# Thresholded score mixing, layer norm, shared expert and top-2 expert mixture

A Trainium2 kernel in raw Bass, and a series of changes to it. Each change is traced through the code, then its result is given.

The kernel handles four batches of 512 rows: scores are formed on the tensor queue, a per-row threshold is searched by the vector and scalar queues, masked scores are added into the rows, and a layer norm follows. The normalised rows feed a shared expert and then, in blocks of 128 rows, the top two of eight routed experts. Weights arrive as fp32 in staging space, partly inside unused columns of `W`, and are split into fp16 high and low parts that the tensor queue multiplies into PSUM banks. The buffer `sgt` has two alternating halves, used for row sums and squares and for the shared expert's gate. Ordering between queues is explicit: instructions increment named semaphores on completion and queues wait with `wait_ge`.

## The inputs

The reference program's inputs, by name, type and shape:

~~~text
x: float32 [4, 512, 512]
ctx_512: float32 [4, 512, 128]
L0_xattn_Wq: float32 [128, 128]
L0_xattn_Wk: float32 [128, 128]
L0_xattn_gamma_raw: float32 []
L0_ffn_router_w: float32 [8, 512]
L0_ffn_gate_w: float32 [8, 512, 352]
L0_ffn_up_w: float32 [8, 512, 352]
L0_ffn_down_w: float32 [8, 352, 512]
L0_ffn_s_gate_w: float32 [512, 704]
L0_ffn_s_gate_b: float32 [704]
L0_ffn_s_up_w: float32 [512, 704]
L0_ffn_s_up_b: float32 [704]
L0_ffn_s_down_w: float32 [704, 512]
L0_ffn_s_down_b: float32 [512]
~~~

## The kernel

This version passes the check below. Parts that the changes do not touch are left out, as marked.

~~~python
from contextlib import ExitStack
import concourse.bass as bass
from concourse import mybir
F32 = mybir.dt.float32
F16 = mybir.dt.float16
I32 = mybir.dt.int32
U32 = mybir.dt.uint32
ALU = mybir.AluOpType
ACT = mybir.ActivationFunctionType
AX = mybir.AxisListType
P = 128
NB, S, D = 4, 512, 512
TB = S // P
NT = NB * TB
T = NB * S
C = 128
KD = D // P
E, TOPK = 8, 2
I = 352
SI = 704
HEADS = 4
EPS = 1e-5
KTH = int(S * 0.3)
WIN = 8
MIDDLE = KTH - WIN / 2 - 0.5
PROBES = 4
MAX_ACT_TILES = 3
START_Z = 0.52
SLOPE = 185.0
UNIT = 2.0 ** -10
WIDE = 9.0e-4
HALF_BITS = 0x1FBD1DF5
XS, WS, HS = 16.0, 64.0, 4.0
XW = XS * WS
HW = HS * WS
DOWN_ROWS = [0, 128, I - P]
DOWN_ZERO = [0, 0, 2 * P - (I - P)]
SH_ROWS = [0, 128, 256, 384, 512, SI - P]
SH_TAIL = SI - 5 * P
SH_ZERO = [0, 0, 0, 0, 0, P - SH_TAIL]
DC, SC = len(DOWN_ROWS), len(SH_ROWS)
GU = 2 * I
GU_HI, GU_LO = 0, KD * GU
DN_HI, DN_LO = 2 * KD * GU, 2 * KD * GU + DC * D
EW = DN_LO + DC * D
SH = (E - 2) * EW
SG_HI, SG_LO = SH, SH + KD * 2 * SI
SD_HI, SD_LO = SH + 2 * KD * 2 * SI, SH + 2 * KD * 2 * SI + SC * D
BLOCKS = T * TOPK // P + E - 1
SURE = 33
HEAD_BLOCKS = 21
GROUP = 8
TABLE_AT = {3: (0, 8), 4: (8, 16), 5: (16, 2 * NT)}
PLACES = 4
AT_BANK = [2, 3, 0, 1]
CONTEXT_AT, PROJ_AT = 2, 3
DUMMY = T
BCOLS = BLOCKS + BLOCKS % 2
ROW = 2 * D + 4
# ... lines 60 to 75 left out
UNITS = weight_units()
EARLY = 2 * KD
PER_EXPERT = KD + DC
RANKED = EARLY + SC
SECOND = RANKED + PER_EXPERT
LATE = RANKED + (E - 2) * PER_EXPERT
LAST = LATE + PER_EXPERT
def act_tiles(b):
    return MAX_ACT_TILES if b == 1 else 2
def counts_before(b):
    return PROBES * sum(act_tiles(i) for i in range(b))
SUMMED = 2
X_STEPS = 2 * TB + 1
PE_LOWS = range(KD, 2 * KD)
LOW_PARTS = 2 * len(PE_LOWS)
def lows_done(n):
    return n - len(PE_LOWS)
FIRST_AT = [0, 2, 2, 2, 1, 1]
FIRST_LOW = [0, 0, 2, 2, 0, 2]
SECOND_AT = [2, 2, 0, 0]
BLOCK_AT = [2, 3, 3] + [2] * (HEAD_BLOCKS - 3)
AHEAD = sum(FIRST_AT) - PER_EXPERT
assert sum(FIRST_LOW) + 1 == PER_EXPERT
assert AHEAD + sum(SECOND_AT) + sum(BLOCK_AT) == len(UNITS) - SECOND
assert all(AHEAD + sum(SECOND_AT) + sum(BLOCK_AT[:4 * r - 1]) >= PER_EXPERT * r for r in range(1, E))
def place_of(n):
    return (n - RANKED) % PLACES
def stage_counts():
    at, out = [0] * PLACES, []
    for n, (src, *_) in enumerate(UNITS):
        if n < RANKED:
            out.append(16 * len(src))
        else:
            at[place_of(n)] += 16 * len(src)
            out.append(at[place_of(n)])
    return out
STAGED = stage_counts()
def build(nc, x, ctx_in, wq, wk, gamma, router, gate, up, down, s_gate, s_gate_b, s_up, s_up_b, s_down, s_down_b,
          out, xn_dram):
    es = ExitStack()
    def sb(name, shape, dt=F32):
        return es.enter_context(nc.sbuf_tensor(name, shape, dt))
    def sem(name):
        return es.enter_context(nc.semaphore(name))
    def staged(n):
        cols = UNITS[n][3]
        if n < RANKED:
            at = 3 * EW + 2 * SI * n
            return W[:, at:at + 2 * cols].bitcast(F32), d_early[n]
        place = place_of(n)
        if place < 2:
            return stage[:, place, 0:cols], d_stage[place]
        return simf[:, (place - 2) * SI:(place - 2) * SI + cols], d_stage[place]
    dram = {"gate": gate, "up": up, "down": down, "s_gate": s_gate, "s_up": s_up, "s_down": s_down}
    W = sb("W", [P, E * EW], F16)
# ... lines 131 to 197 left out
    def rv(at, n):
        return rt[:, at:at + n]
# ... lines 200 to 248 left out
    bank = [es.enter_context(nc.psum_tensor(f"bank{i}", [P, 512], F32)) for i in range(8)]
# ... lines 250 to 299 left out
    s_key = sem("s_key")
    s_order = sem("s_order")
    s_whi = sem("s_whi")
    s_wloD = sem("s_wloD")
    s_lowps = sem("s_lowps")
    s_wloA = sem("s_wloA")
    s_cnt = sem("s_cnt")
    s_probe = sem("s_probe")
    s_xnD = sem("s_xnD")
    s_nrm = sem("s_nrm")
    s_xhi = sem("s_xhi")
    s_x2hi = sem("s_x2hi")
    s_top2 = sem("s_top2")
# ... lines 313 to 337 left out
    N_CONST = 12
# ... lines 339 to 414 left out
    def _(pool):
        chain = [0]
        def link(ins):
            chain[0] += 1
            ins.then_inc(s_pool, 1)
            pool.wait_ge(s_pool, chain[0])
# ... lines 421 to 425 left out
        pool.tensor_copy(ident16[:, :], ident[:, :]).then_inc(s_const, 1)
        pool.iota(rank8[:, :], [[1, 8]], base=1, channel_multiplier=0, allow_small_or_imprecise_dtypes=True).then_inc(s_const, 1)
        pool.memset(pw[:, 1, :], -0.5)
        for b in range(2):
# ... lines 430 to 432 left out
        last.then_inc(s_const, 1)
        pool.wait_ge(s_const, 4)
        pool.memset(tail_lo[0:P - SH_TAIL, :], 0.0)
        link(pool.memset(hS[0:P - SH_TAIL, 1, SC - 1, :], 0.0))
        link(pool.memset(hS[32:33, 1, SC - 1, :], 1.0))
        pool.memset(hS[0:1, 1, SC - 1, :], 1.0).then_inc(s_const, 1)
        def power(n):
            pool.wait_ge(s_var, n + 1)
            pool.tensor_tensor(rstd[:, :], pw[:, 0, :], pw[:, 1, :], ALU.pow).then_inc(s_rstd, 1)
        def add_shared(b, t, src):
            g = TB * b + t
            pool.wait_ge(s_y, g + 1)
            pool.wait_ge(d_x1, 16 * TB * (b + 1))
            pool.dma_start(out[g * P:(g + 1) * P, :], src, accum_op=ALU.add).then_inc(d_y[t], 16)
        def routing_constants():
            link(pool.memset(upper, 1.0))
# ... lines 449 to 451 left out
            pool.wait_ge(s_A, NT)
            pool.iota(io8, [[1, E]], base=0, channel_multiplier=0, allow_small_or_imprecise_dtypes=True).then_inc(s_const, 1)
            pool.iota(k128, [[P, 16]], base=0, channel_multiplier=0, allow_small_or_imprecise_dtypes=True).then_inc(s_const, 1)
            pool.iota(iota, [[1, P]], base=0, channel_multiplier=0, allow_small_or_imprecise_dtypes=True).then_inc(s_const, 1)
            pool.iota(tokn.rearrange("p (g k) -> p g k", k=2), [[P, NT], [0, 2]], base=1, channel_multiplier=1, allow_small_or_imprecise_dtypes=True).then_inc(s_const, 1)
            pool.iota(dumf, [[0, 1]], base=DUMMY + 1, channel_multiplier=1, allow_small_or_imprecise_dtypes=True).then_inc(s_const, 1)
            pool.wait_ge(s_badr, NB)
            pool.wait_ge(s_const, N_CONST - 3)
            pool.tensor_copy(iota16, iota).then_inc(s_const, 1)
        for b in range(NB):
            power(2 * b)
            pool.wait_ge(s_bad, b + 1)
            pool.partition_all_reduce(bad[:, 1:2], bad[:, 0:1], P, bass.bass_isa.ReduceOp.max).then_inc(s_badr, 1)
            power(2 * b + 1)
            if b == NB - 1:
                routing_constants()
            if b:
                for t in range(TB):
                    add_shared(b - 1, t, ys[:, t, :])
        def gather(j, p):
            link2(pool.tensor_copy(gidx[:, p:p + 1], idx[:, bass.ds(j, 1)]), s_gi, j + 1)
            pool.indirect_dma_start(out=xrow[p][:, :], out_offset=None, in_=xn_dram,
                                    in_offset=bass.IndirectOffsetOnAxis(ap=gidx[:, p:p + 1], axis=0)).then_inc(d_xg[p], 16)
        def scatter(j, m, p):
# ... lines 476 to 483 left out
            pool.indirect_dma_start(out=out, out_offset=bass.IndirectOffsetOnAxis(ap=sidx[:, p:p + 1], axis=0),
                                    in_=y2[:, p, :], in_offset=None, compute_op=ALU.add).then_inc(d_sc[p], 16)
        def link2(ins, s, v):
            ins.then_inc(s, 1)
# ... lines 488 to 499 left out
        gather(2, 0)
        def step(j, m, p, fetch=True, alone=False, ends=False):
            if fetch:
                pool.wait_ge(s_x2, j + 2)
# ... lines 504 to 508 left out
        def close(j):
            scatter(j, j // 2, j % 2)
        def finish(j):
            for i in range(2):
                pool.wait_ge(d_sc[i], 16 * ((j + 2 - i) // 2))
                pool.wait_ge(d_xg[i], 16 * ((min(j + 3, BLOCKS - 1) + 2 - i) // 2))
        run_blocks(pool, used, step, close, finish)
    @block.scalar
    def _(act):
        loads = iter(range(EARLY, len(UNITS)))
        def split_hi(n):
            src, hi, lo, cols, zero = UNITS[n]
            if n == LATE:
                act.wait_ge(s_gu, NB * SC)
            if n == LAST:
                act.wait_ge(s_yps, NT)
            place, loaded = staged(n)
            act.wait_ge(loaded, STAGED[n])
            act.activation(W[:, hi:hi + cols], place, ACT.Copy, scale=WS).then_inc(s_whi, 1)
        def split_some(k):
            for _ in range(k):
                split_hi(next(loads))
        act.wait_ge(s_wT, 1)
        act.activation(wqk[:, :], bank[0][:, 0:C], ACT.Copy).then_inc(s_wTc, 1)
        def early_hi(n):
            src, hi, lo, cols, zero = UNITS[n]
            place, loaded = staged(n)
            act.wait_ge(loaded, STAGED[n])
            act.activation(W[:, hi:hi + cols], place, ACT.Copy, scale=WS).then_inc(s_ehi, 1)
        def round_low(f):
            act.wait_ge(s_lowps, f + 1)
            lo = UNITS[PE_LOWS[f // 2]][2] + (f % 2) * (SI // 2)
            act.activation(W[:, lo:lo + SI // 2], bank[4 + f % 4][:, 0:SI // 2], ACT.Copy, scale=WS).then_inc(s_wloA, 1)
        def small_inputs():
            act.wait_ge(s_wT, 2)
            act.activation(rwT[:, :, 0:E], bank[2][:, 0:KD * E].rearrange("p (c e) -> p c e", c=KD), ACT.Copy, scale=WS).then_inc(s_wTc, 1)
            act.wait_ge(d_in, 16 * (3 + 2 * SC))
            act.wait_ge(s_const, 5)
            act.activation(tail_lo[0:1, :], ysh[0:1, 1, :], ACT.Copy, scale=HW).then_inc(s_wTc, 1)
            act.activation(gam[:, 1:2], gam[:, 0:1], ACT.Sigmoid).then_inc(s_gam, 1)
        def context_T(b):
            act.wait_ge(s_cT, 2 * b + 1)
            act.activation(qT[:, :], bank[0][:, :], ACT.Copy).then_inc(s_cTc, 1)
        def proj(b):
            act.wait_ge(s_cT, 2 * b + 2)
            act.activation(kT[:, :], bank[1][:, :], ACT.Copy).then_inc(s_cTc, 1)
        def scores(b, t):
            g = TB * b + t
            act.wait_ge(s_sim, g + 1)
            if b:
                act.wait_ge(s_AT, TB * b)
                act.wait_ge(s_x1, TB * (b - 1) + t + 1)
            act.activation(sim[:, t, :], bank[t % 2][:, :], ACT.Copy, scale=UNIT).then_inc(s_simc, 1)
        def sig_scores(b, t):
            g = TB * b + t
            act.wait_ge(s_simc, g + 1)
            if b:
                act.wait_ge(s_A, g - TB + 1)
            act.activation(sigs[t], sim[:, t, :], ACT.Sigmoid, scale=1.0 / ((C / HEADS) ** 0.5 * HEADS * UNIT)).then_inc(s_sigA, 1)
        def sh_sig(b, q):
            n = SC * b + q
            act.wait_ge(s_gu, n + 1)
            if n == 0:
                act.wait_ge(s_xsum, 2 * X_STEPS)
            if n >= 2:
                act.wait_ge(s_hlo, n - 1)
            src, dst = (slice(0, P), slice(0, P)) if q < SC - 1 else (slice(0, SH_TAIL), slice(P - SH_TAIL, P))
            act.activation(sgt[dst, q % 2, :], bank[4 + 2 * (q % 2)][src, :], ACT.Silu, bias=bias[src, 0, q:q + 1],
                           scale=1.0 / XW).then_inc(s_sg, 1)
        def sh_hi(b, q):
            n = SC * b + q
# ... lines 580 to 583 left out
            if q == SC - 1:
                act.activation(hS[rows, 1, q, :], sgt[rows, q % 2, :], ACT.Copy, scale=HS / XW)
            act.activation(hS[rows, 0, q, :], sgt[rows, q % 2, :], ACT.Copy, scale=HS / XW).then_inc(s_hhi, 1)
        def normalise(b, t):
            if t == 0:
                act.wait_ge(s_nrm, b + 1)
                act.wait_ge(d_x1, 16 * TB * (b + 1))
            act.activation(xs[b % 2][:, t, :], xs[b % 2][:, t, :], ACT.Identity, bias=aff[:, 1, t:t + 1],
                           scale=rstd[:, t:t + 1]).then_inc(s_xn, 1)
        def x_hi(b, t):
            g = TB * b + t
            act.wait_ge(s_xnT, g + 1)
            if b and t == 0:
                act.wait_ge(s_gu, SC * b)
            act.activation(xT[:, 0, :, t * P:(t + 1) * P], bank[2 + t % 2][:, :].rearrange("p (c t) -> p c t", c=KD),
                           ACT.Copy).then_inc(s_xhi, 1)
        def count(b, it):
            act.wait_ge(s_probe, PROBES * b + it + 1)
            for t in range(TB - act_tiles(b), TB):
                act.activation(signs[:, t - (TB - act_tiles(b)), :], sim[:, t, :], ACT.Sign, bias=nprobe[:, t:t + 1],
                               accum_out=probe[:, 1, t:t + 1]).then_inc(s_cnt, 1)
        def apply_ln(b):
            act.wait_ge(s_aff, b + 1)
            for t in range(TB):
                act.activation(xs[b % 2][:, t, :], xs[b % 2][:, t, :], ACT.Identity, bias=aff[:, 1, t:t + 1],
                               scale=aff[:, 0, t:t + 1]).then_inc(s_xa, 1)
        def shared_out(b, t, dst):
            g = TB * b + t
            act.wait_ge(s_yps, g + 1)
            if 0 < b < NB - 1:
                act.wait_ge(d_y[t], 16 * b)
            act.activation(dst, bank[4 + t][:, :], ACT.Copy, scale=1.0 / HW).then_inc(s_y, 1)
        def x_total(b, t):
            act.wait_ge(d_x[b], 16)
            if b and t == 0:
                act.wait_ge(s_aff, 1)
            if b or t > 1:
                act.wait_ge(s_xsum, X_STEPS * b + max(t - 1, 0))
            act.activation(sgt[:, t % 2, :], xs[b][:, t, :], ACT.Copy, accum_out=x_sum[:, 0, t:t + 1]).then_inc(s_xsum, 1)
        def x_mean(b):
            act.wait_ge(s_xsum, X_STEPS * b + TB)
            act.activation(x_sum[:, 1, :], x_sum[:, 0, :], ACT.Copy, scale=-1.0 / D).then_inc(s_xsum, 1)
        def x_square(b, t):
            act.wait_ge(s_xsum, X_STEPS * b + TB + max(t, 1))
            act.activation(sgt[:, t % 2, :], xs[b][:, t, :], ACT.Square, bias=x_sum[:, 1, t:t + 1],
                           accum_out=x_sum[:, 2, t:t + 1]).then_inc(s_xsum, 1)
        context_T(0)
        early_hi(0)
# ... lines 632 to 643 left out
        def first_batch():
# ... lines 645 to 652 left out
            for t in range(TB):
                x_square(0, t)
            small_inputs()
            for t in range(TB):
                sig_scores(0, t)
            context_T(1)
            split_some(SC - 2)
            proj(1)
            apply_ln(0)
            split_some(2)
            for f in range(4):
                round_low(f)
            for t in range(TB):
                x_total(1, t)
            x_mean(1)
            for f in range(4, LOW_PARTS):
                round_low(f)
        def second_batch():
            sh_sig(0, 0)
            count(1, 1)
            count(1, 2)
            sh_hi(0, 0)
            sh_sig(0, 1)
            count(1, 3)
            context_T(2)
            sh_hi(0, 1)
            sh_sig(0, 2)
            for t in range(TB):
                sig_scores(1, t)
            proj(2)
            sh_hi(0, 2)
            sh_sig(0, 3)
            apply_ln(1)
            for q in range(4, SC):
                sh_hi(0, q - 1)
                sh_sig(0, q)
            sh_hi(0, SC - 1)
# ... lines 690 to 711 left out
        for b in range(NB):
# ... lines 713 to 727 left out
                shared_out(b - 1, 1, ys[:, 1, :])
            if 0 < b < NB - 1:
                count(b + 1, 0)
            x_hi(b, 2)
            x_hi(b, 3)
            if b == 0:
                for t in range(TB):
                    x_square(1, t)
                count(1, 0)
        shared_out(NB - 2, 2, ys[:, 2, :])
        shared_out(NB - 2, 3, ys[:, 3, :])
        act.wait_ge(s_xnT, NT)
        for q in range(SC):
            sh_sig(NB - 1, q)
            if q == 0:
                act.wait_ge(s_top2, 1)
                act.activation(wt[:, 0, :], wt[:, 1, :], ACT.Sigmoid, scale=1.0 / XW).then_inc(s_wt, 1)
                act.wait_ge(s_wt, 1)
                act.activation(wt[:, 1, :], wt[:, 1, :], ACT.Sigmoid, scale=-1.0 / XW).then_inc(s_wt, 1)
                act.wait_ge(s_wt, 2)
                for i in range(TB):
# ... lines 749 to 756 left out
        def routed_x(j, p):
            act.wait_ge(s_x2ps, j + 1)
            if not (isinstance(j, int) and j < 2):
                act.wait_ge(s_gu2, j - 1)
            act.activation(xT2[:, p, 0, :, :], bank[0][:, :].rearrange("p (c t) -> p c t", c=KD), ACT.Copy).then_inc(s_x2hi, 1)
        for t in range(TB):
            if t < TB - 1:
# ... lines 764 to 767 left out
        def routed_sig(j, p):
            act.wait_ge(s_gu2, j + 1)
            act.activation(sg2[:, p, :], bank[4 + 2 * p][:, 0:I], ACT.Silu, scale=1.0 / XW).then_inc(s_sig2, 1)
        def routed_h(j, p):
            act.wait_ge(s_h2ps, j + 1)
            if not (isinstance(j, int) and j < 2):
                act.wait_ge(s_y2ps, j - 1)
            act.activation(hT2[:, 0, :, p, :], bank[1][:, 0:DC * P].rearrange("p (c t) -> p c t", c=DC), ACT.Copy).then_inc(s_h2hi, 1)
        def routed_y(j, m, p):
            act.wait_ge(s_y2ps, j + 1)
            if isinstance(j, int) and j < 2:
                act.wait_ge(d_y[2 + p], 16 * NB)
            else:
                act.wait_ge(d_sc[p], 16 * m)
            act.activation(y2[:, p, :], bank[2 + p][:, :], ACT.Copy, scale=wcol[:, bass.ds(j, 1)]).then_inc(s_y2, 1)
        def step(j, m, p, fetch=True, alone=False, ends=False):
            first_block = isinstance(j, int) and j == 0
            if not first_block and not alone:
                routed_h(j - 1, 1 - p)
            if first_block or not (isinstance(j, int) and j == BLOCKS - 1):
                routed_x(j + 1, 1 - p)
            if isinstance(j, int) and 0 < j < HEAD_BLOCKS:
                split_some(BLOCK_AT[j])
            routed_sig(j, p)
            if first_block:
                shared_out(NB - 1, TB - 1, ylasts[TB - 1])
                split_some(BLOCK_AT[j])
            elif not alone:
                routed_y(j - 1, m if p else m - 1, 1 - p)
        act.wait_ge(s_route, 1)
        def close(j):
            routed_h(j, j % 2)
            routed_y(j, j // 2, j % 2)
        def finish(j):
            pass
        run_blocks(act, used, step, close, finish)
    @block.tensor
    def _(pe):
        def keep_on(n, o=bank[7]):
            for _ in range(n):
                pe.matmul(o[:, :], zeros16[:, 0:P], zeros16[:, 0:512], start=True, stop=True)
        def form_low(f):
            n = PE_LOWS[f // 2]
            at = (f % 2) * (SI // 2)
            pe.wait_ge(s_ehi, n + 1)
            pe.wait_ge(s_const, 2)
            if f >= 4:
                pe.wait_ge(s_wloA, f - 3)
            o = bank[4 + f % 4][:, 0:SI // 2]
            hi = UNITS[n][1] + at
            pe.matmul(o, ident[:, :], staged(n)[0][:, at:at + SI // 2], start=True, stop=False)
            pe.matmul(o, minus16[:, :], W[:, hi:hi + SI // 2], start=False, stop=True).then_inc(s_lowps, 1)
        pe.wait_ge(s_zero, 1)
        keep_on(4)
        pe.wait_ge(s_const, 1)
        pe.wait_ge(d_w, 32)
        pe.matmul(bank[0][:, 0:C], below[:, 0:C], below[:, C:2 * C], start=True, stop=True).then_inc(s_wT, 1)
        def transpose_router():
            pe.wait_ge(d_in, 16 * (3 + 2 * SC))
# ... lines 827 to 829 left out
        def context_T(b):
            pe.wait_ge(d_ctx, 16 * (b + 1))
            if b == 0:
                pe.wait_ge(s_wTc, 1)
            else:
                pe.wait_ge(s_simc, TB * b)
                if b > 1:
                    pe.wait_ge(s_lgc, b - 1)
            for t in range(TB):
                last = pe.transpose(bank[0][:, t * P:(t + 1) * P], kT[:, t * C:(t + 1) * C], ident[:, :])
            last.then_inc(s_cT, 1)
        def proj(b):
            pe.wait_ge(s_cTc, 2 * b + 1)
            pe.matmul(bank[1][:, :], wqk[:, :], qT[:, :], start=True, stop=True).then_inc(s_cT, 1)
        def scores(b, t):
            g = TB * b + t
            if t == 0:
                pe.wait_ge(s_cTc, 2 * b + 2)
            if t < 2:
                if b:
                    pe.wait_ge(s_x1, TB * (b - 1) + t + 3)
            else:
                pe.wait_ge(s_simc, g - 1)
            pe.matmul(bank[t % 2][:, :], kT[:, t * P:(t + 1) * P], qT[:, :], start=True, stop=True).then_inc(s_sim, 1)
        def transpose_A(b, t):
            g = TB * b + t
            if t == 0:
# ... lines 857 to 859 left out
                else:
                    pe.wait_ge(s_rw, 1)
                pe.wait_ge(s_cTc, 2 * min(b + 2, NB))
                if b:
                    pe.wait_ge(s_lgc, b)
            for m in range(TB):
# ... lines 866 to 868 left out
                else:
                    last = pe.transpose(o, a, ident[:, :])
            last.then_inc(s_AT, 1)
        def masked_A(t):
            if t == 0:
                pe.wait_ge(s_rw, 1)
            pe.wait_ge(s_A, t + 1)
            pe.matmul(bank[AT_BANK[t]][:, :], ident[:, :], sim[:, t, :], start=True, stop=False)
        def transpose_xn(b, t):
            g = TB * b + t
            pe.wait_ge(*normalised(b, t))
            if t >= 2:
                pe.wait_ge(s_xT, g - 1)
            for c in range(KD):
                last = pe.transpose(bank[2 + t % 2][:, c * P:(c + 1) * P], xs[b % 2][:, t, c * P:(c + 1) * P], ident[:, :])
            last.then_inc(s_xnT, 1)
        def logits(b):
            pe.wait_ge(s_xT, TB * (b + 1))
            pe.wait_ge(s_simc, min(TB * (b + 2), NT))
            for t in range(TB):
                o = bank[0][:, 2 * t * E:2 * (t + 1) * E]
# ... lines 890 to 894 left out
        def shared_up(b, q):
            n = SC * b + q
            if n == 0:
                pe.wait_ge(s_wloD, KD)
                pe.wait_ge(s_wloA, LOW_PARTS)
            if q == 0:
# ... lines 901 to 914 left out
        def down_part(b, t, tiles, last=False):
            o = bank[4 + t][:, :]
            for q in tiles:
                pe.wait_ge(s_hlo, SC * b + q + 1)
                hh, hl = (hS[:, s, q, t * P:(t + 1) * P] for s in range(2))
                wh, wl = W[:, SD_HI + q * D:SD_HI + (q + 1) * D], W[:, SD_LO + q * D:SD_LO + (q + 1) * D]
                pe.matmul(o, hh, wh, start=(q == 0), stop=False)
                if q < SC - 1:
                    pe.matmul(o, hh, wl, start=False, stop=False)
                    done = pe.matmul(o, hl, wh, start=False, stop=False)
                else:
                    done = pe.matmul(o, hl, wl, start=False, stop=True)
            if last:
                done.then_inc(s_yps, 1)
        def shared_down(b, t):
            down_part(b, t, range(SC), True)
        def down_first(b, tiles):
            pe.wait_ge(s_t2, SC * b + SC - 1 + (2 in tiles))
            if b == 0:
                pe.wait_ge(s_wloD, lows_done(RANKED))
            for t in tiles:
                down_part(b, t, range(SC - 2))
        def shared_down_pair(b):
            pe.wait_ge(s_t2, SC * b + SC - 1)
            if b == 0:
                pe.wait_ge(s_wloD, lows_done(RANKED))
            for t in range(2):
                down_part(b, t, range(SC - 1))
            for t in range(2):
                down_part(b, t, [SC - 1], True)
        def rank():
            pe.wait_ge(s_sel, 1)
# ... lines 947 to 974 left out
        for b in range(NB):
# ... lines 976 to 979 left out
                        context_T(b + 1)
                    if b + 1 < NB and q == 2:
                        proj(b + 1)
            else:
                context_T(1)
                proj(1)
                keep_on(7, bank[3])
                for t in range(SUMMED):
                    masked_A(t)
            for t in range(TB):
                transpose_A(b, t)
            if b == 0:
                for f in range(4, LOW_PARTS):
# ... lines 993 to 1019 left out
        def routed_x(j, m, p):
            pe.wait_ge(d_xg[p], 16 * (m + 1))
            if isinstance(j, int) and j == 0:
                pe.wait_ge(s_route, 1)
            else:
                pe.wait_ge(s_x2, j)
            for c in range(KD):
                last = pe.transpose(bank[0][:, c * P:(c + 1) * P], xrow[p][:, c * P:(c + 1) * P], ident[:, :])
            last.then_inc(s_x2ps, 1)
# ... lines 1029 to 1091 left out
        def close(j):
            routed_hT(j, j % 2)
            routed_down(j, j % 2, where(j))
# ... lines 1095 to 1098 left out
    def _(dve):
        chain = [0]
        def link(ins):
            chain[0] += 1
            ins.then_inc(s_chain, 1)
            dve.wait_ge(s_chain, chain[0])
        dve.memset(ylast[:, :, :], 0.0).then_inc(s_zero, 1)
        def weight_lo(n):
            src, hi, lo, cols, zero = UNITS[n]
            if n < EARLY:
                dve.wait_ge(s_ehi, n + 1)
            else:
                dve.wait_ge(s_whi, n - EARLY + 1)
            rows = slice(P - SH_TAIL, P) if n == RANKED - 1 else slice(0, P)
            last = dve.scalar_tensor_tensor(W[rows, lo:lo + cols], staged(n)[0][rows], WS, W[rows, hi:hi + cols], ALU.mult, ALU.subtract)
            if zero and n >= RANKED:
                link(last)
                link(dve.memset(W[0:zero, hi:hi + cols], 0.0))
                last = dve.memset(W[0:zero, lo:lo + cols], 0.0)
            last.then_inc(s_wloD, 1)
# ... lines 1119 to 1121 left out
        def small_parts():
            dve.wait_ge(d_in, 16 * (3 + 2 * SC))
            dve.wait_ge(s_wTc, 3)
            dve.scalar_tensor_tensor(rwT[:, :, E:2 * E], bank[2][:, 0:KD * E].rearrange("p (c e) -> p c e", c=KD), WS,
                                     rwT[:, :, 0:E], ALU.mult, ALU.subtract)
            dve.scalar_tensor_tensor(tail_lo[32:33, :], ysh[0:1, 1, :], HW, tail_lo[0:1, :], ALU.mult, ALU.subtract).then_inc(s_rw, 1)
            dve.tensor_scalar(biasS[:, 1, :], bias[:, 1, :], XW, None, ALU.mult)
        def gamma_parts():
            dve.wait_ge(s_gam, 1)
            dve.tensor_scalar(gam[:, 2:3], gam[:, 1:2], -1.0, 1.0, ALU.mult, ALU.add)
            link(dve.tensor_scalar(gam[:, 3:4], gam[:, 1:2], 0.5, None, ALU.mult))
        def row_stats(src, tiles):
            for t in tiles:
                last = dve.bn_stats(stats[:, t, :], src[:, t, :])
            return last
        def x_variance(b):
            dve.wait_ge(s_xsum, X_STEPS * (b + 1))
            dve.tensor_scalar(pw[:, 0, :], x_sum[:, 2, :], 1.0 / D, EPS, ALU.mult, ALU.add).then_inc(s_var, 1)
        def variance():
            for t in range(TB):
                last = dve.bn_aggr(mv[:, t, :], stats[:, t, :])
            link(last)
            dve.tensor_scalar(pw[:, 0, :], mv[:, :, 1], EPS, None, ALU.add).then_inc(s_var, 1)
        def score_stats(b, tiles):
            for t in tiles:
                dve.wait_ge(s_simc, TB * b + t + 1)
                last = dve.bn_stats(sim_stats[:, t, :], sim[:, t, :])
                if b == 0 and t == 0:
                    weight_lo(3)
            return last
        def threshold_start(b):
            if b == 0:
                link(score_stats(0, range(TB)))
            elif b > 1:
                link(score_stats(b, range(2, TB)))
            for t in range(TB):
                last = dve.bn_aggr(sim_mv[:, t, :], sim_stats[:, t, :])
            link(last)
            if b > 1:
                dve.wait_ge(d_x[b % 2], 16 * (b // 2 + 1))
                row_stats(xs[b % 2], range(0, 2))
            link(dve.tensor_scalar(spread[:, 0, :], sim_mv[:, :, 1], 1e-36, None, ALU.max))
            half = spread[:, 1, :].bitcast(I32)
            link(dve.tensor_scalar(half, spread[:, 0, :].bitcast(I32), 1, None, ALU.logical_shift_right))
            link(dve.tensor_scalar(half, half, HALF_BITS, None, ALU.add))
            std = spread[:, 1, :]
            dve.scalar_tensor_tensor(probe[:, 0, :], std, START_Z, sim_mv[:, :, 0], ALU.mult, ALU.add)
            dve.scalar_tensor_tensor(lo_[:, 0, :], std, START_Z - 1, sim_mv[:, :, 0], ALU.mult, ALU.add)
            dve.scalar_tensor_tensor(hi_[:, 0, :], std, START_Z + 1, sim_mv[:, :, 0], ALU.mult, ALU.add)
            for end, count in ((lo_, MIDDLE + SLOPE), (hi_, MIDDLE - SLOPE)):
                dve.memset(end[:, 1, 0:TB - act_tiles(b)], count)
                last = dve.memset(end[:, 1, TB - act_tiles(b):TB], 2 * count - S)
            link(last)
            dve.tensor_scalar(nprobe[:, :], probe[:, 0, :], -1.0, None, ALU.mult).then_inc(s_probe, 1)
        def threshold_probe(b, it):
# ... lines 1177 to 1184 left out
                x_variance(1)
                copy_logits(0)
            if b == 1 and it == 1:
                shared_hidden(0, 0)
            if b == 1 and it == 2:
                layer_norm_x(1)
                weight_lo(12)
            if b == 1 and it == 3:
                shared_hidden(0, 1)
                weight_lo(13)
            if b > 1 and it == 0:
                link(row_stats(xs[b % 2], range(2, TB)))
                x_lo(b - 1, 2)
# ... lines 1198 to 1214 left out
            if it < PROBES - 1:
# ... lines 1216 to 1220 left out
                dve.tensor_tensor(nprobe[:, :], dif[:, 0, :], lo_[:, 0, :], ALU.subtract)
                dve.tensor_tensor(probe[:, 0, :], lo_[:, 0, :], dif[:, 0, :], ALU.subtract).then_inc(s_probe, 1)
                dve.wait_ge(s_probe, PROBES * b + it + 2)
        def threshold_end(b):
            for end in (lo_, hi_):
                acts = end[:, 1, TB - act_tiles(b):TB]
                last = dve.tensor_scalar(acts, acts, 0.5, S / 2, ALU.mult, ALU.add)
            link(last)
            link(dve.tensor_scalar(msk[:, 0, :], lo_[:, 1, :], float(KTH - 1), None, ALU.is_le))
            for w in range(2):
                last = dve.copy_predicated(hi_[:, w, :], msk[:, 0, :].bitcast(U32), lo_[:, w, :])
            link(last)
            if b > 1:
                shared_hidden(b - 1, 1)
            for t in range(TB):
                threshold_below(t)
                if b and t == 2:
                    shared_hidden(b - 1, 2)
                if b == 0 and t == 1:
                    x_variance(0)
            if b == 0:
                gamma_parts()
                layer_norm_x(0)
            link(dve.tensor_scalar(dif[:, 0, :], hi_[:, 1, :], -1.0, float(KTH), ALU.mult, ALU.add))
            dve.tensor_scalar(msk[:, 0, :], hi_[:, 1, :], float(KTH - WIN), None, ALU.is_lt)
            dve.tensor_tensor(msk[:, 2, :], top[:, :, 0], hi_[:, 0, :], ALU.is_equal)
            dve.tensor_scalar(msk[:, 3, :], sim_mv[:, :, 1], WIDE, None, ALU.is_gt)
            link(dve.tensor_scalar(msk[:, 1, :], hi_[:, 1, :], float(KTH - 1), None, ALU.is_gt))
            dve.tensor_reduce(bad[:, 0:1], msk[:, :, :].rearrange("p k t -> p (k t)"), AX.X, ALU.max).then_inc(s_bad, 1)
            for t in range(TB):
                last = dve.scalar_tensor_tensor(pick[:, t, :], rank8[:, :], dif[:, 0, t:t + 1], top[:, t, :], ALU.is_equal, ALU.mult)
            link(last)
            link(dve.tensor_reduce(thr[:, :], pick[:, :, :], AX.X, ALU.add))
            if b == 0:
                weight_lo(8)
                weight_lo(9)
        def threshold_below(t):
            link(dve.scalar_tensor_tensor(below[:, :], sim[:, t, :], hi_[:, 0, t:t + 1], sim[:, t, :], ALU.is_gt, ALU.subtract,
                                          reverse1=True))
            link(dve.max(top[:, t, :], below[:, :]))
        def threshold_check(b):
            dve.wait_ge(s_badr, b + 1)
            link(dve.tensor_copy(badi[:, :], bad[:, 1:2]))
            if b:
                shared_hidden(b - 1, 3)
            else:
                weight_lo(10)
                small_parts()
            missed = dve.value_load(badi[0:1, 0:1], min_val=0, max_val=1)
            rounds = KTH // 8
            per_tile = 1 + 2 * rounds + 2
            with dve.If(missed > 0):
                for t in range(TB):
# ... lines 1274 to 1285 left out
            with dve.Else():
                dve.sem_inc(s_fall, TB * per_tile)
            dve.wait_ge(s_fall, (b + 1) * TB * per_tile)
        def layer_norm_x(b):
            dve.wait_ge(s_rstd, 2 * b + 1)
            link(dve.tensor_scalar(aff[:, 0, :], rstd[:, :], gam[:, 2:3], None, ALU.mult))
            if b > 1:
                link(dve.scalar_tensor_tensor(aff[:, 1, :], mv[:, :, 0], -1.0, aff[:, 0, :], ALU.mult, ALU.mult))
            else:
                link(dve.tensor_tensor(aff[:, 1, :], x_sum[:, 1, :], aff[:, 0, :], ALU.mult))
            dve.tensor_scalar(aff[:, 0, :], aff[:, 0, :], 1.0, None, ALU.add).then_inc(s_aff, 1)
        def mask(b):
            for t in range(TB):
# ... lines 1299 to 1302 left out
        def residual(b):
# ... lines 1304 to 1310 left out
            for t in range(TB):
                g = TB * b + t
                dve.wait_ge(s_AT, g + 1)
                dve.scalar_tensor_tensor(xs[b % 2][:, t, :], bank[AT_BANK[t]][:, :], gam[:, 3:4], xs[b % 2][:, t, :], ALU.mult,
                                         ALU.add).then_inc(s_x1, 1)
            dve.wait_ge(s_x1, TB * (b + 1))
        def normalise(b):
            link(row_stats(xs[b % 2], range(TB)))
            variance()
            if b:
                shared_lo(b - 1, SC - 1)
            else:
                weight_lo(11)
            if b + 1 < NB:
                score_stats(b + 1, range(0, 2))
            dve.wait_ge(s_rstd, 2 * b + 2)
            link(dve.tensor_scalar(rstd[:, :], rstd[:, :], XS, None, ALU.mult))
            dve.scalar_tensor_tensor(aff[:, 1, :], mv[:, :, 0], -1.0, rstd[:, :], ALU.mult, ALU.mult).then_inc(s_nrm, 1)
            if b == 0:
                dve.wait_ge(s_nrm, 1)
                dve.wait_ge(d_x1, 16 * TB)
                for t in range(2, TB):
                    dve.tensor_scalar(xs[0][:, t, :], xs[0][:, t, :], rstd[:, t:t + 1], aff[:, 1, t:t + 1], ALU.mult,
                                      ALU.add).then_inc(s_xnD, 1)
            if b == 0:
                link(score_stats(1, range(2, TB)))
            if b in (0, NB - 1):
                for t in range(TB):
                    x_lo(b, t)
        def x_lo(b, t):
            dve.wait_ge(s_xhi, TB * b + t + 1)
            cols = slice(t * P, (t + 1) * P)
            dve.tensor_tensor(xT[:, 1, :, cols], bank[2 + t % 2][:, :].rearrange("p (c t) -> p c t", c=KD), xT[:, 0, :, cols],
                              ALU.subtract).then_inc(s_xT, 1)
        def copy_logits(b):
            dve.wait_ge(s_lg, b + 1)
            tiles = slice(TB * b, TB * (b + 1))
            halves = bank[0][:, 0:2 * TB * E].rearrange("p (t s e) -> p t s e", t=TB, s=2)
            link(dve.tensor_copy(lg[:, tiles, :], halves[:, :, 0, :]))
            dve.tensor_tensor(lg[:, tiles, :], halves[:, :, 1, :], lg[:, tiles, :], ALU.add).then_inc(s_lgc, 1)
            dve.wait_ge(s_lgc, b + 1)
        def largest_logits(tiles):
# ... lines 1353 to 1358 left out
        def shared_lo(b, q):
            n = SC * b + q
            dve.wait_ge(s_hhi, n + 1)
            rows = slice(SH_ZERO[q], P)
            low = hS[:, 1, q, :] if q < SC - 1 else hS[0:SH_TAIL, 0, q, :]
            dve.scalar_tensor_tensor(low, sgt[rows, q % 2, :], HS / XW, hS[rows, 0, q, :], ALU.mult,
                                     ALU.subtract).then_inc(s_hlo, 1)
        def shared_hidden(b, q, last_lo=True):
            n = SC * b + q
            if q:
                shared_lo(b, q - 1)
            dve.wait_ge(s_sg, n + 1)
            rows = slice(SH_ZERO[q], P)
            ups = bank[5 + 2 * (q % 2)] if q < SC - 1 else bank[4 + 2 * (q % 2)]
            dve.scalar_tensor_tensor(sgt[rows, q % 2, :], ups[rows, :], biasS[rows, 1, q:q + 1], sgt[rows, q % 2, :],
                                     ALU.add, ALU.mult).then_inc(s_t2, 1)
            if q == SC - 1 and last_lo:
                shared_lo(b, q)
# ... lines 1377 to 1426 left out
        def later_weights(k):
            for _ in range(k):
                weight_lo(next(later))
# ... lines 1430 to 1467 left out
        def routed_x(j, p):
            weights = xrow[p][:, D:ROW // 2]
            dve.wait_ge(s_x2hi, j + 1)
            dve.tensor_tensor(second[:, p:p + 1], weights[:, 1:2], choice[:, 1, bass.ds(j, 1)], ALU.mult).then_inc(s_wsel, 1)
            dve.wait_ge(s_wsel, j + 1)
            dve.sem_inc(s_held, 1)
            dve.scalar_tensor_tensor(wcol[:, bass.ds(j, 1)], weights[:, 0:1], choice[:, 0, bass.ds(j, 1)], second[:, p:p + 1],
                                     ALU.mult, ALU.add)
            dve.tensor_tensor(xT2[:, p, 1, :, :], bank[0][:, :].rearrange("p (c t) -> p c t", c=KD), xT2[:, p, 0, :, :],
                              ALU.subtract).then_inc(s_x2, 1)
        def routed_hidden(j, p):
            dve.wait_ge(s_sig2, j + 1)
            if not (isinstance(j, int) and j < 2):
                dve.wait_ge(s_h2ps, j - 1)
            dve.scalar_tensor_tensor(h2[:, p, :], bank[5 + 2 * p][:, 0:I], HS / XW, sg2[:, p, :], ALU.mult,
                                     ALU.mult).then_inc(s_h2, 1)
        def routed_h(j, p):
            dve.wait_ge(s_h2hi, j + 1)
            dve.tensor_tensor(hT2[:, 1, :, p, :], bank[1][:, 0:DC * P].rearrange("p (c t) -> p c t", c=DC),
                              hT2[:, 0, :, p, :], ALU.subtract).then_inc(s_h2lo, 1)
        def step(j, m, p, fetch=True, alone=False, ends=False):
            first_block = isinstance(j, int) and j == 0
            if not first_block and not alone:
                routed_h(j - 1, 1 - p)
            if first_block or not (isinstance(j, int) and j == BLOCKS - 1):
                routed_x(j + 1, 1 - p)
            if isinstance(j, int) and 0 < j < HEAD_BLOCKS:
                later_weights(BLOCK_AT[j])
            routed_hidden(j, p)
            if first_block:
                later_weights(BLOCK_AT[j])
        routed_x(0, 0)
        later_weights(sum(SECOND_AT))
        def close(j):
            routed_h(j, j % 2)
        def finish(j):
            pass
        run_blocks(dve, used, step, close, finish)
    es.close()
def run_blocks(eng, used, step, close, finish):
    for j in range(HEAD_BLOCKS):
        step(j, j // 2, j % 2)
    with eng.Fori(0, (SURE - HEAD_BLOCKS) // 2) as i:
        step(2 * i + HEAD_BLOCKS, i + HEAD_BLOCKS // 2, 1)
        step(2 * i + (HEAD_BLOCKS + 1), i + (HEAD_BLOCKS // 2 + 1), 0)
    count = eng.value_load(used, min_val=0, max_val=BLOCKS)
    rest(eng, count, SURE, False, step, close, finish)
# ... lines 1515 to 1527 left out
def kernel(**inputs):
# ... lines 1529 to 1539 left out
    for name, shape in shapes.items():
        arrays[name + "_in"] = np.ascontiguousarray(inputs[name]).reshape(shape)
        args.append(nc.dram_tensor(name + "_in", shape, F32, kind="ExternalInput").ap())
    out = nc.dram_tensor("out_dram", (T + P, D), F32, kind="ExternalOutput").ap()
    xn_dram = nc.dram_tensor("xn_dram", (T + P, ROW // 2), F32, kind="Internal").ap()
# ... lines 1545 to 1548 left out
~~~

## The check

Each version is built for the chip and then run in the instruction-level simulator with its race detector on. The run must end, and the outputs must be finite and agree with the reference within bounds. A version can fail by a data race (a PSUM bank conflict among them), a semaphore race, a deadlock, NaN or inf, wrong values, a read of memory that it has not written, or a refusal by the build. The simulator fills memory that was never written with NaN and refuses most reads of bytes that still belong to an earlier tile.

## Change 1, to the kernel above

~~~diff
--- before.py
+++ after.py
@@ -92,12 +92,12 @@
     return n - len(PE_LOWS)
 FIRST_AT = [0, 2, 2, 2, 1, 1]
 FIRST_LOW = [0, 0, 2, 2, 0, 2]
-SECOND_AT = [2, 2, 0, 0]
-BLOCK_AT = [2, 3, 3] + [2] * (HEAD_BLOCKS - 3)
+SECOND_AT = [2, 2, 2, 0]
+BLOCK_UNITS = 2
 AHEAD = sum(FIRST_AT) - PER_EXPERT
 assert sum(FIRST_LOW) + 1 == PER_EXPERT
-assert AHEAD + sum(SECOND_AT) + sum(BLOCK_AT) == len(UNITS) - SECOND
-assert all(AHEAD + sum(SECOND_AT) + sum(BLOCK_AT[:4 * r - 1]) >= PER_EXPERT * r for r in range(1, E))
+assert AHEAD + sum(SECOND_AT) + BLOCK_UNITS * HEAD_BLOCKS == len(UNITS) - SECOND
+assert all(AHEAD + sum(SECOND_AT) + BLOCK_UNITS * min(4 * r - 1, HEAD_BLOCKS) >= PER_EXPERT * r for r in range(1, E))
 def place_of(n):
     return (n - RANKED) % PLACES
 def stage_counts():
@@ -568,8 +568,6 @@
         def sh_sig(b, q):
             n = SC * b + q
             act.wait_ge(s_gu, n + 1)
-            if n == 0:
-                act.wait_ge(s_xsum, 2 * X_STEPS)
             if n >= 2:
                 act.wait_ge(s_hlo, n - 1)
             src, dst = (slice(0, P), slice(0, P)) if q < SC - 1 else (slice(0, SH_TAIL), slice(P - SH_TAIL, P))
@@ -656,15 +654,16 @@
             for t in range(TB):
                 sig_scores(0, t)
             context_T(1)
-            split_some(SC - 2)
+            split_some(SC)
+            apply_ln(0)
             proj(1)
-            apply_ln(0)
-            split_some(2)
             for f in range(4):
                 round_low(f)
             for t in range(TB):
                 x_total(1, t)
             x_mean(1)
+            for t in range(TB):
+                x_square(1, t)
             for f in range(4, LOW_PARTS):
                 round_low(f)
         def second_batch():
@@ -731,8 +730,6 @@
             x_hi(b, 2)
             x_hi(b, 3)
             if b == 0:
-                for t in range(TB):
-                    x_square(1, t)
                 count(1, 0)
         shared_out(NB - 2, 2, ys[:, 2, :])
         shared_out(NB - 2, 3, ys[:, 3, :])
@@ -787,11 +784,11 @@
             if first_block or not (isinstance(j, int) and j == BLOCKS - 1):
                 routed_x(j + 1, 1 - p)
             if isinstance(j, int) and 0 < j < HEAD_BLOCKS:
-                split_some(BLOCK_AT[j])
+                split_some(BLOCK_UNITS)
             routed_sig(j, p)
             if first_block:
+                split_some(BLOCK_UNITS)
                 shared_out(NB - 1, TB - 1, ylasts[TB - 1])
-                split_some(BLOCK_AT[j])
             elif not alone:
                 routed_y(j - 1, m if p else m - 1, 1 - p)
         act.wait_ge(s_route, 1)
@@ -803,9 +800,9 @@
         run_blocks(act, used, step, close, finish)
     @block.tensor
     def _(pe):
-        def keep_on(n, o=bank[7]):
+        def keep_on(n):
             for _ in range(n):
-                pe.matmul(o[:, :], zeros16[:, 0:P], zeros16[:, 0:512], start=True, stop=True)
+                pe.matmul(bank[7][:, :], zeros16[:, 0:P], zeros16[:, 0:512], start=True, stop=True)
         def form_low(f):
             n = PE_LOWS[f // 2]
             at = (f % 2) * (SI // 2)
@@ -872,6 +869,7 @@
         def masked_A(t):
             if t == 0:
                 pe.wait_ge(s_rw, 1)
+                pe.wait_ge(s_cTc, 4)
             pe.wait_ge(s_A, t + 1)
             pe.matmul(bank[AT_BANK[t]][:, :], ident[:, :], sim[:, t, :], start=True, stop=False)
         def transpose_xn(b, t):
@@ -983,7 +981,6 @@
             else:
                 context_T(1)
                 proj(1)
-                keep_on(7, bank[3])
                 for t in range(SUMMED):
                     masked_A(t)
             for t in range(TB):
@@ -1150,10 +1147,7 @@
                     weight_lo(3)
             return last
         def threshold_start(b):
-            if b == 0:
-                link(score_stats(0, range(TB)))
-            elif b > 1:
-                link(score_stats(b, range(2, TB)))
+            link(score_stats(b, range(TB) if b == 0 else range(2, TB)))
             for t in range(TB):
                 last = dve.bn_aggr(sim_mv[:, t, :], sim_stats[:, t, :])
             link(last)
@@ -1230,14 +1224,15 @@
             for w in range(2):
                 last = dve.copy_predicated(hi_[:, w, :], msk[:, 0, :].bitcast(U32), lo_[:, w, :])
             link(last)
-            if b > 1:
+            if b:
                 shared_hidden(b - 1, 1)
             for t in range(TB):
                 threshold_below(t)
                 if b and t == 2:
                     shared_hidden(b - 1, 2)
                 if b == 0 and t == 1:
-                    x_variance(0)
+                    dve.wait_ge(s_xsum, 2 * TB + 1)
+                    dve.tensor_scalar(pw[:, 0, :], x_sum[:, 2, :], 1.0 / D, EPS, ALU.mult, ALU.add).then_inc(s_var, 1)
             if b == 0:
                 gamma_parts()
                 layer_norm_x(0)
@@ -1289,7 +1284,7 @@
         def layer_norm_x(b):
             dve.wait_ge(s_rstd, 2 * b + 1)
             link(dve.tensor_scalar(aff[:, 0, :], rstd[:, :], gam[:, 2:3], None, ALU.mult))
-            if b > 1:
+            if b:
                 link(dve.scalar_tensor_tensor(aff[:, 1, :], mv[:, :, 0], -1.0, aff[:, 0, :], ALU.mult, ALU.mult))
             else:
                 link(dve.tensor_tensor(aff[:, 1, :], x_sum[:, 1, :], aff[:, 0, :], ALU.mult))
@@ -1332,8 +1327,6 @@
                 for t in range(2, TB):
                     dve.tensor_scalar(xs[0][:, t, :], xs[0][:, t, :], rstd[:, t:t + 1], aff[:, 1, t:t + 1], ALU.mult,
                                       ALU.add).then_inc(s_xnD, 1)
-            if b == 0:
-                link(score_stats(1, range(2, TB)))
             if b in (0, NB - 1):
                 for t in range(TB):
                     x_lo(b, t)
@@ -1492,10 +1485,10 @@
             if first_block or not (isinstance(j, int) and j == BLOCKS - 1):
                 routed_x(j + 1, 1 - p)
             if isinstance(j, int) and 0 < j < HEAD_BLOCKS:
-                later_weights(BLOCK_AT[j])
+                later_weights(BLOCK_UNITS)
             routed_hidden(j, p)
             if first_block:
-                later_weights(BLOCK_AT[j])
+                later_weights(BLOCK_UNITS)
         routed_x(0, 0)
         later_weights(sum(SECOND_AT))
         def close(j):
~~~

This change reorders the first-batch work, flattens the per-block weight counts, drops `sh_sig`'s `s_xsum` wait, and widens the `if b:` branches in `threshold_end` and `layer_norm_x`. Two things are to be checked: whether `shared_hidden(0, 1)` is issued exactly once with its `s_t2` and `s_hlo` counts matching, and whether `mv` holds batch 1's row statistics when `layer_norm_x(1)` reads it.

`threshold_probe` keeps `shared_hidden(0, 1)` under `if b == 1 and it == 3:`, and `threshold_end(1)` now makes the same call, because `if b:` is true for 1. Each call starts with `shared_lo(0, 0)`, which waits only for `s_hhi` at 1 and reads half 0 of `sgt`. The first call raises `s_hlo` to 1, which is exactly what `sh_sig(0, 2)` awaits before its Silu writes half 0. In `second_batch` that Silu stands behind `count(1, 3)`, `context_T(2)` and `sh_hi(0, 1)`. The second `shared_lo(0, 0)` finds `s_hhi` already at 1 and does not wait for `s_sg` at 3. Its read and that write are unordered, which is a data race.

`layer_norm_x(1)` now takes its mean from `mv`, which `variance()` in `normalise(0)` filled from batch 0's rows after the residual. Batch 1's negated mean lies in `x_sum[:, 1, :]`. That is a second fault, of wrong values, but values are compared only after a run ends, and the race stops the run before that.

Verdict: it fails with a data race.

Result: the version failed with a data race.

~~~text
RaceCondition: Single-core race (core 0)
READ(sgt) without proper synchronization with prior op WRITE(sgt) which is Activation instruction #96, but this READ is only synchronized with Activation instructions through #93.
Prior Instruction I-1454 : ACT Activation wait:S[s_hlo]>=1 out=[dt.float32@sgt_set:[[1024, 128], [1, 512]]] in=[dt.float32@bank4_set:[[512, 128], [1, 512]], dt.float32@bias_set+2:[[12, 128], [1, 1]], 0.0009765625, 0] func=ActivationFunctionType.Silu  update:S[s_sg]++1
[cut]
~~~

## Change 2, to the kernel above

~~~diff
--- before.py
+++ after.py
@@ -92,12 +92,12 @@
     return n - len(PE_LOWS)
 FIRST_AT = [0, 2, 2, 2, 1, 1]
 FIRST_LOW = [0, 0, 2, 2, 0, 2]
-SECOND_AT = [2, 2, 0, 0]
-BLOCK_AT = [2, 3, 3] + [2] * (HEAD_BLOCKS - 3)
+SECOND_AT = [2, 2, 2, 0]
+BLOCK_UNITS = 2
 AHEAD = sum(FIRST_AT) - PER_EXPERT
 assert sum(FIRST_LOW) + 1 == PER_EXPERT
-assert AHEAD + sum(SECOND_AT) + sum(BLOCK_AT) == len(UNITS) - SECOND
-assert all(AHEAD + sum(SECOND_AT) + sum(BLOCK_AT[:4 * r - 1]) >= PER_EXPERT * r for r in range(1, E))
+assert AHEAD + sum(SECOND_AT) + BLOCK_UNITS * HEAD_BLOCKS == len(UNITS) - SECOND
+assert all(AHEAD + sum(SECOND_AT) + BLOCK_UNITS * min(4 * r - 1, HEAD_BLOCKS) >= PER_EXPERT * r for r in range(1, E))
 def place_of(n):
     return (n - RANKED) % PLACES
 def stage_counts():
@@ -568,8 +568,6 @@
         def sh_sig(b, q):
             n = SC * b + q
             act.wait_ge(s_gu, n + 1)
-            if n == 0:
-                act.wait_ge(s_xsum, 2 * X_STEPS)
             if n >= 2:
                 act.wait_ge(s_hlo, n - 1)
             src, dst = (slice(0, P), slice(0, P)) if q < SC - 1 else (slice(0, SH_TAIL), slice(P - SH_TAIL, P))
@@ -656,15 +654,16 @@
             for t in range(TB):
                 sig_scores(0, t)
             context_T(1)
-            split_some(SC - 2)
+            split_some(SC)
+            apply_ln(0)
             proj(1)
-            apply_ln(0)
-            split_some(2)
             for f in range(4):
                 round_low(f)
             for t in range(TB):
                 x_total(1, t)
             x_mean(1)
+            for t in range(TB):
+                x_square(1, t)
             for f in range(4, LOW_PARTS):
                 round_low(f)
         def second_batch():
@@ -731,8 +730,6 @@
             x_hi(b, 2)
             x_hi(b, 3)
             if b == 0:
-                for t in range(TB):
-                    x_square(1, t)
                 count(1, 0)
         shared_out(NB - 2, 2, ys[:, 2, :])
         shared_out(NB - 2, 3, ys[:, 3, :])
@@ -787,11 +784,11 @@
             if first_block or not (isinstance(j, int) and j == BLOCKS - 1):
                 routed_x(j + 1, 1 - p)
             if isinstance(j, int) and 0 < j < HEAD_BLOCKS:
-                split_some(BLOCK_AT[j])
+                split_some(BLOCK_UNITS)
             routed_sig(j, p)
             if first_block:
+                split_some(BLOCK_UNITS)
                 shared_out(NB - 1, TB - 1, ylasts[TB - 1])
-                split_some(BLOCK_AT[j])
             elif not alone:
                 routed_y(j - 1, m if p else m - 1, 1 - p)
         act.wait_ge(s_route, 1)
@@ -803,9 +800,9 @@
         run_blocks(act, used, step, close, finish)
     @block.tensor
     def _(pe):
-        def keep_on(n, o=bank[7]):
+        def keep_on(n):
             for _ in range(n):
-                pe.matmul(o[:, :], zeros16[:, 0:P], zeros16[:, 0:512], start=True, stop=True)
+                pe.matmul(bank[7][:, :], zeros16[:, 0:P], zeros16[:, 0:512], start=True, stop=True)
         def form_low(f):
             n = PE_LOWS[f // 2]
             at = (f % 2) * (SI // 2)
@@ -872,6 +869,7 @@
         def masked_A(t):
             if t == 0:
                 pe.wait_ge(s_rw, 1)
+                pe.wait_ge(s_cTc, 4)
             pe.wait_ge(s_A, t + 1)
             pe.matmul(bank[AT_BANK[t]][:, :], ident[:, :], sim[:, t, :], start=True, stop=False)
         def transpose_xn(b, t):
@@ -983,7 +981,6 @@
             else:
                 context_T(1)
                 proj(1)
-                keep_on(7, bank[3])
                 for t in range(SUMMED):
                     masked_A(t)
             for t in range(TB):
@@ -1150,10 +1147,7 @@
                     weight_lo(3)
             return last
         def threshold_start(b):
-            if b == 0:
-                link(score_stats(0, range(TB)))
-            elif b > 1:
-                link(score_stats(b, range(2, TB)))
+            link(score_stats(b, range(TB) if b == 0 else range(2, TB)))
             for t in range(TB):
                 last = dve.bn_aggr(sim_mv[:, t, :], sim_stats[:, t, :])
             link(last)
@@ -1332,8 +1326,6 @@
                 for t in range(2, TB):
                     dve.tensor_scalar(xs[0][:, t, :], xs[0][:, t, :], rstd[:, t:t + 1], aff[:, 1, t:t + 1], ALU.mult,
                                       ALU.add).then_inc(s_xnD, 1)
-            if b == 0:
-                link(score_stats(1, range(2, TB)))
             if b in (0, NB - 1):
                 for t in range(TB):
                     x_lo(b, t)
@@ -1492,10 +1484,10 @@
             if first_block or not (isinstance(j, int) and j == BLOCKS - 1):
                 routed_x(j + 1, 1 - p)
             if isinstance(j, int) and 0 < j < HEAD_BLOCKS:
-                later_weights(BLOCK_AT[j])
+                later_weights(BLOCK_UNITS)
             routed_hidden(j, p)
             if first_block:
-                later_weights(BLOCK_AT[j])
+                later_weights(BLOCK_UNITS)
         routed_x(0, 0)
         later_weights(sum(SECOND_AT))
         def close(j):
~~~

This change reorders the first-batch work, moves `x_square(1, t)` earlier, drops `sh_sig`'s `s_xsum` wait, adds an `s_cTc` wait to `masked_A`, and flattens the per-block weight counts. Two things are to be checked: whether every `x_square(1, t)` write of `sgt` is ordered before `sh_sig(0, 0)` writes it, and whether `s_cTc` can reach 4 without depending on work behind `masked_A`.

In `first_batch` the four `x_square(1, t)` are followed by `round_low(4)` to `round_low(7)`, whose increments bring `s_wloA` to `LOW_PARTS` = 8. `shared_up(0, 0)` begins with `pe.wait_ge(s_wloD, KD)` and `pe.wait_ge(s_wloA, LOW_PARTS)`, and `sh_sig(0, 0)` waits for its matmuls on `s_gu`. The Trainium skill's page "PSUM — Partial Sum Buffer" calls ScalarE's queue strict FIFO, so the eighth increment follows every square. The Silu's write of `sgt` is therefore ordered behind all four.

`s_cTc` reaches 3 from `context_T(1)` and 4 from `proj(1)`; the tensor queue issues its halves of both ahead of `masked_A(0)`. On ACT, `proj(1)` stands behind `split_some(SC)`, which needs loaded weights, and `apply_ln(0)`, which needs `s_aff` at 1. That comes from `layer_norm_x(0)`, through `power(0)` and `x_variance(0)`, from squares of batch 0 that ACT issued earlier. No link passes through `masked_A`, so the count arrives. The flattened unit counts give 1 + 6 + 42 = 49, equal to the earlier 1 + 4 + 44.

Verdict: it passes the check.

Result: the version passed the check.

## Change 3, on top of change 2

~~~diff
--- before.py
+++ after.py
@@ -88,8 +88,9 @@
 X_STEPS = 2 * TB + 1
 PE_LOWS = range(KD, 2 * KD)
 LOW_PARTS = 2 * len(PE_LOWS)
+POOL_LOWS = range(2 * KD, 2 * KD + SC - 1)
 def lows_done(n):
-    return n - len(PE_LOWS)
+    return n - len(PE_LOWS) - len(POOL_LOWS)
 FIRST_AT = [0, 2, 2, 2, 1, 1]
 FIRST_LOW = [0, 0, 2, 2, 0, 2]
 SECOND_AT = [2, 2, 2, 0]
@@ -303,6 +304,8 @@
     s_wloD = sem("s_wloD")
     s_lowps = sem("s_lowps")
     s_wloA = sem("s_wloA")
+    s_scaled = sem("s_scaled")
+    s_wloP = sem("s_wloP")
     s_cnt = sem("s_cnt")
     s_probe = sem("s_probe")
     s_xnD = sem("s_xnD")
@@ -436,6 +439,14 @@
         link(pool.memset(hS[0:P - SH_TAIL, 1, SC - 1, :], 0.0))
         link(pool.memset(hS[32:33, 1, SC - 1, :], 1.0))
         pool.memset(hS[0:1, 1, SC - 1, :], 1.0).then_inc(s_const, 1)
+        def scale_weight(n):
+            st, loaded = staged(n)
+            pool.wait_ge(loaded, STAGED[n])
+            pool.tensor_scalar(st, st, WS, 1.0, ALU.mult, ALU.mult).then_inc(s_scaled, 1)
+        def weight_lo(n):
+            src, hi, lo, cols, zero = UNITS[n]
+            pool.wait_ge(s_whi, n - EARLY + 1)
+            pool.tensor_tensor(W[:, lo:lo + cols], staged(n)[0], W[:, hi:hi + cols], ALU.subtract).then_inc(s_wloP, 1)
         def power(n):
             pool.wait_ge(s_var, n + 1)
             pool.tensor_tensor(rstd[:, :], pw[:, 0, :], pw[:, 1, :], ALU.pow).then_inc(s_rstd, 1)
@@ -458,11 +469,22 @@
             pool.wait_ge(s_badr, NB)
             pool.wait_ge(s_const, N_CONST - 3)
             pool.tensor_copy(iota16, iota).then_inc(s_const, 1)
+        for n in POOL_LOWS:
+            scale_weight(n)
         for b in range(NB):
             power(2 * b)
             pool.wait_ge(s_bad, b + 1)
             pool.partition_all_reduce(bad[:, 1:2], bad[:, 0:1], P, bass.bass_isa.ReduceOp.max).then_inc(s_badr, 1)
+            if b == 0:
+                pool.wait_ge(s_AT, 1)
+                pool.wait_ge(s_scaled, len(POOL_LOWS))
+                for n in POOL_LOWS[:4]:
+                    weight_lo(n)
             power(2 * b + 1)
+            if b == 0:
+                pool.wait_ge(s_xnD, 2)
+                for n in POOL_LOWS[4:]:
+                    weight_lo(n)
             if b == NB - 1:
                 routing_constants()
             if b:
@@ -524,7 +546,9 @@
                 act.wait_ge(s_yps, NT)
             place, loaded = staged(n)
             act.wait_ge(loaded, STAGED[n])
-            act.activation(W[:, hi:hi + cols], place, ACT.Copy, scale=WS).then_inc(s_whi, 1)
+            if n in POOL_LOWS:
+                act.wait_ge(s_scaled, n - EARLY + 1)
+            act.activation(W[:, hi:hi + cols], place, ACT.Copy, scale=1.0 if n in POOL_LOWS else WS).then_inc(s_whi, 1)
         def split_some(k):
             for _ in range(k):
                 split_hi(next(loads))
@@ -568,6 +592,8 @@
         def sh_sig(b, q):
             n = SC * b + q
             act.wait_ge(s_gu, n + 1)
+            if n == 0:
+                act.wait_ge(s_xsum, 2 * X_STEPS)
             if n >= 2:
                 act.wait_ge(s_hlo, n - 1)
             src, dst = (slice(0, P), slice(0, P)) if q < SC - 1 else (slice(0, SH_TAIL), slice(P - SH_TAIL, P))
@@ -662,8 +688,6 @@
             for t in range(TB):
                 x_total(1, t)
             x_mean(1)
-            for t in range(TB):
-                x_square(1, t)
             for f in range(4, LOW_PARTS):
                 round_low(f)
         def second_batch():
@@ -730,6 +754,8 @@
             x_hi(b, 2)
             x_hi(b, 3)
             if b == 0:
+                for t in range(TB):
+                    x_square(1, t)
                 count(1, 0)
         shared_out(NB - 2, 2, ys[:, 2, :])
         shared_out(NB - 2, 3, ys[:, 3, :])
@@ -800,9 +826,9 @@
         run_blocks(act, used, step, close, finish)
     @block.tensor
     def _(pe):
-        def keep_on(n):
+        def keep_on(n, o=bank[7]):
             for _ in range(n):
-                pe.matmul(bank[7][:, :], zeros16[:, 0:P], zeros16[:, 0:512], start=True, stop=True)
+                pe.matmul(o[:, :], zeros16[:, 0:P], zeros16[:, 0:512], start=True, stop=True)
         def form_low(f):
             n = PE_LOWS[f // 2]
             at = (f % 2) * (SI // 2)
@@ -929,12 +955,14 @@
         def down_first(b, tiles):
             pe.wait_ge(s_t2, SC * b + SC - 1 + (2 in tiles))
             if b == 0:
+                pe.wait_ge(s_wloP, len(POOL_LOWS))
                 pe.wait_ge(s_wloD, lows_done(RANKED))
             for t in tiles:
                 down_part(b, t, range(SC - 2))
         def shared_down_pair(b):
             pe.wait_ge(s_t2, SC * b + SC - 1)
             if b == 0:
+                pe.wait_ge(s_wloP, len(POOL_LOWS))
                 pe.wait_ge(s_wloD, lows_done(RANKED))
             for t in range(2):
                 down_part(b, t, range(SC - 1))
@@ -1182,7 +1210,6 @@
                 shared_hidden(0, 0)
             if b == 1 and it == 2:
                 layer_norm_x(1)
-                weight_lo(12)
             if b == 1 and it == 3:
                 shared_hidden(0, 1)
                 weight_lo(13)
@@ -1245,9 +1272,6 @@
                 last = dve.scalar_tensor_tensor(pick[:, t, :], rank8[:, :], dif[:, 0, t:t + 1], top[:, t, :], ALU.is_equal, ALU.mult)
             link(last)
             link(dve.tensor_reduce(thr[:, :], pick[:, :, :], AX.X, ALU.add))
-            if b == 0:
-                weight_lo(8)
-                weight_lo(9)
         def threshold_below(t):
             link(dve.scalar_tensor_tensor(below[:, :], sim[:, t, :], hi_[:, 0, t:t + 1], sim[:, t, :], ALU.is_gt, ALU.subtract,
                                           reverse1=True))
@@ -1258,7 +1282,6 @@
             if b:
                 shared_hidden(b - 1, 3)
             else:
-                weight_lo(10)
                 small_parts()
             missed = dve.value_load(badi[0:1, 0:1], min_val=0, max_val=1)
             rounds = KTH // 8
@@ -1313,8 +1336,6 @@
             variance()
             if b:
                 shared_lo(b - 1, SC - 1)
-            else:
-                weight_lo(11)
             if b + 1 < NB:
                 score_stats(b + 1, range(0, 2))
             dve.wait_ge(s_rstd, 2 * b + 2)
@@ -1326,6 +1347,8 @@
                 for t in range(2, TB):
                     dve.tensor_scalar(xs[0][:, t, :], xs[0][:, t, :], rstd[:, t:t + 1], aff[:, 1, t:t + 1], ALU.mult,
                                       ALU.add).then_inc(s_xnD, 1)
+            if b == 0:
+                link(score_stats(1, range(2, TB)))
             if b in (0, NB - 1):
                 for t in range(TB):
                     x_lo(b, t)
~~~

This change moves five shared down-projection low parts to the Pool queue, with in-place scaling counted by `s_scaled` and results by `s_wloP`, and restores the later `x_square(1, t)`. Two things are to be checked: whether the waits on `s_scaled`, `s_whi`, `s_AT` and `s_xnD` form no cycle, and whether Pool finishes reading each staged unit before its bytes in `W` are rewritten.

The five `scale_weight` calls wait only for loads and raise `s_scaled` to 5. ACT's `split_hi(8)` to `split_hi(12)` wait for 1 to 5 and raise `s_whi`. Pool then runs `power(0)` and the all-reduce before it waits for `s_AT`. The transposes behind `s_AT` follow `masked_A(0)`, which needs `s_rw`, from `threshold_check(0)` after `s_badr` at 1, and `s_cTc` at 4, after `split_some(SC)`. Pool has already supplied `s_badr`, the `s_scaled` counts and the `power(0)` result that `apply_ln(0)`, ahead of `proj(1)`, depends on. `power(1)` then gives `s_rstd` at 2, which `normalise(0)` needs before its two `s_xnD` increments, and Pool awaits those afterwards. There is no cycle. `lows_done(RANKED)` is 14 - 4 - 5 = 5, matching DVE's units 0 to 3 and 13.

The staging slots of units 8 to 12 span columns 37376 to 44415 of `W`, in expert slots 4 and 5. Only 8 + 6 ranked units, two experts, are split before the routed blocks. Pool's reads raise `s_wloP` to 5, `down_first` waits for that, and ACT's `shared_out` for batch 0 waits on the resulting `s_yps`. Those slots are rewritten only later.

Verdict: it passes the check.

Result: the version passed the check.

## Change 4, on top of change 3

~~~diff
--- before.py
+++ after.py
@@ -1009,6 +1009,7 @@
             else:
                 context_T(1)
                 proj(1)
+                keep_on(7, bank[3])
                 for t in range(SUMMED):
                     masked_A(t)
             for t in range(TB):
@@ -1175,7 +1176,10 @@
                     weight_lo(3)
             return last
         def threshold_start(b):
-            link(score_stats(b, range(TB) if b == 0 else range(2, TB)))
+            if b == 0:
+                link(score_stats(0, range(TB)))
+            elif b > 1:
+                link(score_stats(b, range(2, TB)))
             for t in range(TB):
                 last = dve.bn_aggr(sim_mv[:, t, :], sim_stats[:, t, :])
             link(last)
~~~

This change adds seven `keep_on` matmuls into `bank[3]` before `masked_A` and makes `threshold_start` skip `score_stats` for batch 1, leaving it to `normalise(0)`. Two things are to be checked: whether `bank[3]` holds nothing still needed when `keep_on` writes it, and whether all four tiles of `sim_stats` hold batch 1's completed statistics when `threshold_start(1)` reads them.

`keep_on(7, bank[3])` stands after `context_T(1)` and `proj(1)`, which write `bank[0]` and `bank[1]`. The scores of batch 0 use the same two banks, `rwT` is copied from `bank[2]`, and `form_low` uses banks 4 to 7. The data placed in `bank[3]` comes later on the same queue, such as that of `masked_A(1)`, since `AT_BANK[1]` is 3, and of `transpose_xn` for odd tiles. Matmuls complete in program order, and `masked_A(1)` has `start=True`, so it replaces what the seven left. DVE's `residual(0)` reads `bank[3]` only after `s_AT` at 2. Nothing needed is lost.

`normalise(0)` issues `score_stats(1, range(0, 2))`, waiting for `s_simc` at 5 and 6, and later `link(score_stats(1, range(2, TB)))`, waiting for 7 and 8. `link` increments `s_chain` from the last `bn_stats` and makes DVE wait for it; the first two tiles stand ahead of it on a strict FIFO queue. `threshold_start(1)` now skips both branches and starts with `bn_aggr` over four completed tiles. The removed call had recomputed tiles 2 and 3 from the same scores.

Verdict: it passes the check.

Result: the version passed the check.
